# A change to a kernel

A Trainium2 kernel in Tile for eight cores. Each change is traced through the code before it is run; then its result is given, and at the end why.

## The inputs

From the reference program:

~~~python
kernel_name = 'mk_conv_preact_d2_conv_nchw128_fa776f'
_drawn_inputs = setup_float32
def setup_float32(seed: int = 0):
    np.random.seed(seed)
    _w = jnp.asarray
    def _rec_inputs():
        import jax
        import jax.numpy as jnp
        _gk = jax.random.key(0)
        x = -0.0003929 + 0.9999 * jax.random.normal(jax.random.fold_in(_gk, 1), (8, 128, 128, 128), jnp.float32)
        return x
    x = _rec_inputs()
    def _L0_conv_setup():
        import jax, jax.numpy as jnp
        import numpy as np
        HEADS = 4
        DIM_HEAD = 32
        DIM = 128
        HIDDEN = HEADS * DIM_HEAD
        key = jax.random.key(0)
        k1, k2, k3, k4 = jax.random.split(key, 4)
        B, C, H, W = (8, DIM, 128, 128)
        x = jax.random.normal(k1, (B, C, H, W), dtype=jnp.float32)
        w_qkv = jax.random.normal(k2, (3 * HIDDEN, DIM), dtype=jnp.float32) * (1.0 / np.sqrt(DIM))
        w_out = jax.random.normal(k3, (DIM, HIDDEN), dtype=jnp.float32) * (1.0 / np.sqrt(HIDDEN))
        b_out = jax.random.normal(k4, (DIM,), dtype=jnp.float32) * 0.01
        return {'x': x, 'w_qkv': w_qkv, 'w_out': w_out, 'b_out': b_out}
    _L0_conv_all = _L0_conv_setup()
    _L0_conv_in = {k: v for k, v in _L0_conv_all.items() if k in ('w_qkv', 'w_out', 'b_out', )}
    del _L0_conv_all
    def _L1_conv_setup():
        import jax, jax.numpy as jnp
        import numpy as np
        K = 3
        OUT = 128
        PAD = K // 2
        key = jax.random.key(0)
        k1, k2 = jax.random.split(key)
        x = jax.random.normal(k1, (32, 128, 56, 56), dtype=jnp.float32)
        weight = jax.random.normal(k2, (K * K * OUT, 128), dtype=jnp.float32) * 0.05
        return {'x': x, 'weight': weight}
    _L1_conv_all = _L1_conv_setup()
    _L1_conv_in = {k: v for k, v in _L1_conv_all.items() if k in ('weight', )}
    del _L1_conv_all
    return {
        "x": x,
        "L0_conv_w_qkv": _L0_conv_in["w_qkv"],
        "L0_conv_w_out": _L0_conv_in["w_out"],
        "L0_conv_b_out": _L0_conv_in["b_out"],
        "L1_conv_weight": _L1_conv_in["weight"],
    }
def setup_float32(seed=0):
    import zlib
    import numpy as np
    out = dict(_drawn_inputs(seed))
    spreads = {}
    factors = {'L0_conv_b_out': 6.295}
    for name, (base, spread) in spreads.items():
        noise = np.random.default_rng([zlib.crc32(name.encode()), seed]).standard_normal(out[name].shape)
        drawn = base * np.exp(spread * noise) if base else spread * noise
        out[name] = jnp.asarray(drawn.astype(out[name].dtype))
    for name, factor in factors.items():
        out[name] = (out[name] * factor).astype(out[name].dtype)
    return out
def setup_inputs():
    return {k: jnp.asarray(v).astype(jnp.bfloat16) for k, v in setup_float32(0).items()}
~~~

## The kernel

This version passes the check below.

~~~python
import numpy as np
import concourse.bass as bass
import concourse.tile as tile
from contextlib import ExitStack
from concourse import mybir
from concourse.libnrt import ArmIdentity
from concourse.kernels.custom_comms.operand import get_peer_info
F32 = mybir.dt.float32
BF = mybir.dt.bfloat16
I32 = mybir.dt.int32
ALU = mybir.AluOpType
ACTF = mybir.ActivationFunctionType
ENG = mybir.EngineType
G = 4
NR = G
R = 128 // G
PX = R * 128
CR = 8
NC = R // CR
CPX = CR * 128
NSLOT = 6
HW = 16384
def input_shard_spec():
    return {}
def _core_of_rank(arm, r):
    want = arm.logical - arm.logical % 8 + r
    base = int(arm) - int(arm) % 8
    for k in range(base, base + 8):
        a = ArmIdentity(k, n=128)
        if a.logical == want:
            return a
    raise AssertionError("no such core")
def kernel(tc, ins, outs):
    nc = tc.nc
    out = outs[0]
    x_in = ins["x"]
    wqkv, wout = ins["L0_conv_w_qkv"], ins["L0_conv_w_out"]
    bout, wconv = ins["L0_conv_b_out"], ins["L1_conv_weight"]
    eye = np.eye(128, dtype=np.float32)
    ga = np.kron(np.eye(32, dtype=np.float32), np.full((4, 4), 0.25, np.float32))
    msk = np.kron(np.eye(4, dtype=np.float32), np.ones((32, 32), np.float32))
    consts = nc.inline_tensor(np.concatenate([eye, ga, msk], 1), name="consts_k")
    import ml_dtypes
    eye_d = nc.inline_tensor(eye.astype(ml_dtypes.bfloat16), name="eye_k")
    edge = np.ones((8, 128, 4), np.float32)
    for r in range(8):
        edge[r, :, 0] = 0.0 if r % G == 0 else 1.0
        edge[r, :, 1] = 0.0 if r % G == G - 1 else 1.0
    edge[:, :, 2:4] = 1.0 - edge[:, :, 0:2]
    edges = nc.inline_tensor(edge, name="edges_k")
    pid = nc.partition_id()
    h = pid % G
    grp = pid // G
    es = ExitStack()
    with es:
        cst = es.enter_context(tc.sbuf_pool(name="cst", bufs=1))
        big = es.enter_context(tc.sbuf_pool(name="big", bufs=1))
        sm = es.enter_context(tc.sbuf_pool(name="sm", bufs=2))
        ps = es.enter_context(tc.psum_pool(name="ps", bufs=1))
        xs = []
        for k in range(NR):
            xk = big.tile([128, R + 2, 128], BF, name=f"x{k}")
            xs.append(xk)
        def load_x(k, parts):
            n = R // parts
            for j in range(parts):
                nc.sync.dma_start(out=xs[k][:, 1 + j * n:1 + (j + 1) * n, :],
                                  in_=x_in[bass.ds(grp * NR + k, 1), :, bass.ds(h * R + j * n, n), :].rearrange("b c h w -> c (b h) w"))
        def load_halo(k):
            for (row, dst) in (((h * R + 127) % 128, 0), ((h * R + R) % 128, R + 1)):
                nc.sync.dma_start(out=xs[k][:, dst, :],
                                  in_=x_in[bass.ds(grp * NR + k, 1), :, bass.ds(row, 1), :].rearrange("b c h w -> c (b h w)"))
        eyeb = cst.tile([128, 128], BF, name="eyeb")
        nc.scalar.dma_start(out=eyeb[:], in_=eye_d[:, :])
        load_x(0, 4)
        ct = cst.tile([128, 384], F32, name="ct")
        nc.scalar.dma_start(out=ct[:], in_=consts[:, :])
        wq_l = cst.tile([128, 3, 128], BF, name="wq_l")
        nc.scalar.dma_start(out=wq_l[:], in_=wqkv[:, :].rearrange("(t d) c -> d t c", t=3))
        load_x(1, 4)
        wo_l = cst.tile([128, 128], BF, name="wo_l")
        nc.scalar.dma_start(out=wo_l[:], in_=wout[:, :])
        bo = cst.tile([128, 1], BF, name="bo")
        nc.scalar.dma_start(out=bo[:], in_=bout[:].rearrange("(c o) -> c o", o=1))
        ed = cst.tile([128, 4], F32, name="ed")
        nc.sync.dma_start(out=ed[:], in_=edges[bass.ds(pid, 1), :, :].rearrange("a p f -> p (a f)"))
        load_halo(0)
        wc_l = cst.tile([128, 9, 128], BF, name="wc_l")
        def load_rest():
            nc.vector.memset(wc_l[:, 0, 0:1], 0.0)
            nc.vector.memset(xs[2][:, 1, 0:1], 0.0)
            nc.sync.dma_start(out=wc_l[:], in_=wconv[:, :].rearrange("(t o) i -> o t i", t=9))
            load_x(2, 4)
            load_halo(1)
            load_x(3, 4)
            load_halo(2)
            load_halo(3)
        eyef, gaf, mskf = ct[:, 0:128], ct[:, 128:256], ct[:, 256:384]
        onesf = cst.tile([128, 128], F32, name="onesf")
        nc.vector.memset(onesf[:], 1.0)
        xTs = []
        for i in range(2):
            xt = big.tile([128, R, 130], BF, name=f"xT{i}")
            nc.vector.memset(xt[:, :, 128:130], 1.0)
            xTs.append(xt)
        xTs = [xTs[k % 2] for k in range(NR)]
        wkT = cst.tile([128, 128], BF, name="wkT")
        wvT = cst.tile([128, 128], BF, name="wvT")
        woT = cst.tile([128, 128], BF, name="woT")
        wcT = cst.tile([128, 9, 128], BF, name="wcT")
        ws = cst.tile([128, 9, 128], BF, name="ws")
        bof = cst.tile([128, 1], F32, name="bof")
        ex1 = [big.tile([128, G, 130], F32, name=f"exa{k}") for k in range(NR)]
        ex2 = [big.tile([128, G, 130], F32, name=f"exb{k}") for k in range(NR)]
        land = [big.tile([128, 7, CPX], BF, name=f"land{s}") for s in range(NSLOT)]
        def weights_early():
            wt_ps = ps.tile([128, 8, 128], BF, name="wt_ps", tag="wk", bufs=3)
            nc.tensor.transpose(wt_ps[:, 0], wq_l[:, 1], eyeb[:])
            nc.vector.tensor_copy(out=wkT[:], in_=wt_ps[:, 0])
        def weights_mid():
            wt_ps = ps.tile([128, 8, 128], BF, name="wt_ps2", tag="wk", bufs=3)
            nc.tensor.transpose(wt_ps[:, 1], wq_l[:, 2], eyeb[:])
            nc.tensor.transpose(wt_ps[:, 2], wo_l[:], eyeb[:])
            nc.vector.tensor_copy(out=wvT[:], in_=wt_ps[:, 1])
            nc.vector.tensor_copy(out=woT[:], in_=wt_ps[:, 2])
            nc.vector.tensor_copy(out=bof[:], in_=bo[:])
        def weights_late(q):
            ctp = ps.tile([128, 8, 128], BF, name="ctp", tag="wk", bufs=3)
            for t in range(3):
                nc.tensor.transpose(ctp[:, t], wc_l[:, q * 3 + t], eyeb[:])
            nc.scalar.copy(out=wcT[:, q * 3:(q + 1) * 3], in_=ctp[:, 0:3])
        def weights_sums():
            wr = cst.tile([128, 3, 3, 128], F32, name="wr")
            wv4 = wcT[:].rearrange("p (a b) o -> p a b o", a=3)
            for (ry, a0, a1) in ((0, 1, 2), (1, 0, 1), (2, 0, 1)):
                nc.gpsimd.tensor_add(out=wr[:, ry], in0=wv4[:, a0], in1=wv4[:, a1])
                if ry == 1:
                    nc.gpsimd.tensor_add(out=wr[:, ry], in0=wr[:, ry], in1=wv4[:, 2])
            ws4 = ws[:].rearrange("p (a b) o -> p a b o", a=3)
            wtmp = cst.tile([128, 3, 128], F32, name="wtmp")
            nc.gpsimd.tensor_add(out=ws4[:, :, 0], in0=wr[:, :, 1], in1=wr[:, :, 2])
            nc.gpsimd.tensor_add(out=wtmp[:], in0=wr[:, :, 0], in1=wr[:, :, 1])
            nc.gpsimd.tensor_copy(out=ws4[:, :, 2], in_=wtmp[:])
            nc.gpsimd.tensor_add(out=ws4[:, :, 1], in0=wtmp[:], in1=wr[:, :, 2])
        st = [dict() for _ in range(NR)]
        def rsqrt16(v, tag):
            y = sm.tile([128, 1], F32, name="y0" + tag)
            nc.vector.tensor_scalar(out=y[:].bitcast(I32), in0=v[:].bitcast(I32), scalar1=-0.5, scalar2=float(0x5f3759df),
                                    op0=ALU.mult, op1=ALU.add)
            for i, c in enumerate((-3.0, -12.0)):
                u = sm.tile([128, 1], F32, name=f"u{i}" + tag)
                nc.vector.scalar_tensor_tensor(out=u[:], in0=y[:], scalar=v[:], in1=y[:], op0=ALU.mult, op1=ALU.mult)
                w = sm.tile([128, 1], F32, name=f"w{i}" + tag)
                nc.vector.scalar_tensor_tensor(out=w[:], in0=u[:], scalar=c, in1=y[:], op0=ALU.add, op1=ALU.mult)
                y = w
            return y
        def stage1(k):
            s = st[k]
            x, xT = xs[k], xTs[k]
            ng = R // 8
            tps = {}
            def t_(g, half):
                if half == 0:
                    tps[g] = ps.tile([128, 8, 128], BF, name="tp", tag="wk", bufs=3)
                for b in range(half * 4, half * 4 + 4):
                    nc.tensor.transpose(tps[g][:, b], x[:, 1 + g * 8 + b, :], eyeb[:])
                if half == 1:
                    if g % 2 == 1:
                        nc.scalar.copy(out=xT[:, g * 8:(g + 1) * 8, 0:128], in_=tps[g][:])
                    else:
                        nc.vector.tensor_copy(out=xT[:, g * 8:(g + 1) * 8, 0:128], in_=tps[g][:])
            def m_(g, half):
                if g == 0 and half == 0:
                    s["gram"] = ps.tile([128, 512], F32, name="gram", tag="acc", bufs=2)
                for b in range(half * 4, half * 4 + 4):
                    blk = g * 8 + b
                    nc.tensor.matmul(s["gram"][:, 0:129], lhsT=xT[:, blk, 0:128], rhs=xT[:, blk, 0:129],
                                     start=(blk == 0), stop=(blk == R - 1))
                if g == ng - 1 and half == 1:
                    nc.vector.tensor_copy(out=ex1[k][:, 0, 0:129], in_=s["gram"][:, 0:129])
            order = [(t_, 0)]
            for g in range(1, ng):
                order += [(t_, g), (m_, g - 1)]
            order += [(m_, ng - 1)]
            return [(lambda f=f, g=g, hf=hf: f(g, hf)) for f, g in order for hf in (0, 1)]
        def stats(k):
            s = st[k]
            def a_():
                gt = sm.tile([128, 129], F32, name="gt")
                nc.vector.tensor_reduce(out=gt[:], in_=ex1[k][:, :, 0:129].rearrange("p g f -> p f g"),
                                        axis=mybir.AxisListType.X, op=ALU.add)
                mE = sm.tile([128, 2], F32, name="mE")
                nc.vector.tensor_scalar(out=mE[:, 0:1], in0=gt[:, 128:129], scalar1=1.0 / HW, scalar2=None, op0=ALU.mult)
                junk = sm.tile([128, 128], F32, name="junk")
                nc.vector.tensor_tensor_reduce(out=junk[:], in0=gt[:, 0:128], in1=eyef, scale=1.0 / HW, scalar=0.0,
                                               op0=ALU.mult, op1=ALU.add, accum_out=mE[:, 1:2])
                s.update(gt=gt, mE=mE)
            def b_():
                mE = s["mE"]
                g1p = ps.tile([128, 512], F32, name="g1p", tag="ms", bufs=1)
                nc.tensor.matmul(g1p[:, 0:2], lhsT=gaf, rhs=mE[:], start=True, stop=True)
                g1 = sm.tile([128, 2], F32, name="g1")
                nc.vector.tensor_copy(out=g1[:], in_=g1p[:, 0:2])
                gsq = sm.tile([128, 1], F32, name="gsq")
                nc.vector.tensor_mul(out=gsq[:], in0=g1[:, 0:1], in1=g1[:, 0:1])
                ve = sm.tile([128, 1], F32, name="ve")
                nc.vector.scalar_tensor_tensor(out=ve[:], in0=g1[:, 1:2], scalar=1e-5, in1=gsq[:], op0=ALU.add, op1=ALU.subtract)
                y = rsqrt16(ve, "a")
                wkTs = sm.tile([128, 128], BF, name="wkTs")
                nc.vector.tensor_scalar(out=wkTs[:], in0=wkT[:], scalar1=y[:], scalar2=0.0625, op0=ALU.mult, op1=ALU.mult)
                r1 = sm.tile([128, 1], F32, name="r1")
                nc.vector.tensor_scalar(out=r1[:], in0=y[:], scalar1=0.0625, scalar2=None, op0=ALU.mult)
                s.update(g1=g1, r1=r1, wkTs=wkTs)
            return [a_, b_]
        def stats_late(k):
            s = st[k]
            def a_():
                mE, g1, r1 = s["mE"], s["g1"], s["r1"]
                dg = sm.tile([128, 3, 128], F32, name="dg", bufs=1)
                nc.vector.tensor_scalar(out=dg[:, 0], in0=eyef, scalar1=mE[:, 0:1], scalar2=None, op0=ALU.mult)
                nc.vector.tensor_scalar(out=dg[:, 1], in0=eyef, scalar1=g1[:, 0:1], scalar2=None, op0=ALU.mult)
                nc.vector.tensor_scalar(out=dg[:, 2], in0=eyef, scalar1=r1[:], scalar2=None, op0=ALU.mult)
                s["dg"] = dg
            def b_():
                mE, g1, r1, gt, dg = s["mE"], s["g1"], s["r1"], s["gt"], s["dg"]
                bcp = ps.tile([128, 512], F32, name="bcp", tag="ms", bufs=1)
                nc.tensor.matmul(bcp[:, 0:384], lhsT=onesf[:], rhs=dg[:].rearrange("p a b -> p (a b)"), start=True, stop=True)
                g1bc = sm.tile([128, 128], F32, name="g1bc")
                nc.scalar.copy(out=g1bc[:], in_=bcp[:, 128:256])
                wqs = sm.tile([128, 128], BF, name="wqs")
                nc.vector.tensor_tensor(out=wqs[:], in0=wq_l[:, 0], in1=bcp[:, 256:384], op=ALU.mult)
                covx = sm.tile([128, 130], F32, name="covx")
                junk2 = sm.tile([128, 128], F32, name="junk2")
                nc.vector.tensor_scalar(out=junk2[:], in0=bcp[:, 0:128], scalar1=mE[:, 0:1], scalar2=None, op0=ALU.mult)
                nc.vector.scalar_tensor_tensor(out=covx[:, 0:128], in0=gt[:, 0:128], scalar=1.0 / HW, in1=junk2[:],
                                               op0=ALU.mult, op1=ALU.subtract)
                nc.vector.tensor_sub(out=covx[:, 128:129], in0=mE[:, 0:1], in1=g1[:, 0:1])
                nc.vector.tensor_copy(out=covx[:, 129:130], in_=g1[:, 0:1])
                gb = sm.tile([128, 1], F32, name="gb")
                nc.vector.tensor_add(out=gb[:], in0=g1[:, 0:1], in1=bof[:])
                s.update(g1bc=g1bc, wqs=wqs, covx=covx, gb=gb)
            return [a_, b_]
        def stage2(k):
            s = st[k]
            x, xT = xs[k], xTs[k]
            ng = R // 4
            eTs = {}
            def k_(g):
                wkTs = s["wkTs"]
                kp = ps.tile([128, 4, 128], F32, name="kp", tag="wk", bufs=3)
                for b in range(4):
                    nc.tensor.matmul(kp[:, b], lhsT=x[:, 1 + g * 4 + b, :], rhs=wkTs[:], start=True, stop=True)
                eTs[g] = big.tile([128, 4, 128], BF, name="eT", bufs=4)
                nc.scalar.activation(out=eTs[g][:], in_=kp[:], func=ACTF.Exp)
            def a_(g):
                if g == 0:
                    s["pacc"] = ps.tile([128, 512], F32, name="pacc", tag="acc", bufs=2)
                for b in range(4):
                    blk = g * 4 + b
                    nc.tensor.matmul(s["pacc"][:, 0:129], lhsT=eTs[g][:, b], rhs=xT[:, blk, 0:129],
                                     start=(blk == 0), stop=(blk == R - 1))
                if g == ng - 1:
                    nc.vector.tensor_copy(out=ex2[k][:, 0, 0:129], in_=s["pacc"][:, 0:129])
            order = [(k_, 0), (k_, 1)]
            for g in range(2, ng):
                order += [(k_, g), (a_, g - 2)]
            order += [(a_, ng - 2), (a_, ng - 1)]
            return [(lambda f=f, g=g: f(g)) for f, g in order]
        def chain(k):
            s = st[k]
            def mt(n, dt=F32):
                return ps.tile([128, n], dt, name="mp", tag="ms", bufs=1)
            def c0():
                P = sm.tile([128, 129], F32, name="P")
                nc.vector.tensor_reduce(out=P[:], in_=ex2[k][:, :, 0:129].rearrange("p g f -> p f g"),
                                        axis=mybir.AxisListType.X, op=ALU.add)
                rS = sm.tile([128, 1], F32, name="rS")
                nc.vector.reciprocal(out=rS[:], in_=P[:, 128:129])
                pn = sm.tile([128, 128], BF, name="pn")
                nc.vector.scalar_tensor_tensor(out=pn[:], in0=P[:, 0:128], scalar=rS[:], in1=s["g1bc"][:],
                                               op0=ALU.mult, op1=ALU.subtract)
                s["pn"] = pn
            def c1():
                pnTp = mt(128, BF)
                nc.tensor.transpose(pnTp[:], s["pn"][:], eyeb[:])
                pnT = sm.tile([128, 128], BF, name="pnT")
                nc.vector.tensor_scalar(out=pnT[:], in0=pnTp[:], scalar1=s["r1"][:], scalar2=None, op0=ALU.mult)
                s["pnT"] = pnT
            def c2():
                cxp = mt(128)
                nc.tensor.matmul(cxp[:], lhsT=s["pnT"][:], rhs=wvT[:], start=True, stop=True)
                cx = sm.tile([128, 128], BF, name="cx")
                nc.vector.tensor_tensor(out=cx[:], in0=cxp[:], in1=mskf, op=ALU.mult)
                s["cx"] = cx
            def c3():
                up = mt(128)
                nc.tensor.matmul(up[:], lhsT=s["cx"][:], rhs=s["wqs"][:], start=True, stop=True)
                u = sm.tile([128, 128], BF, name="u")
                nc.vector.tensor_copy(out=u[:], in_=up[:])
                s["u"] = u
            def c4():
                u = s["u"]
                mp = mt(256)
                nc.tensor.matmul(mp[:, 0:128], lhsT=u[:], rhs=woT[:], start=True, stop=True)
                nc.tensor.matmul(mp[:, 128:256], lhsT=woT[:], rhs=u[:], start=True, stop=True)
                aT = sm.tile([128, 128], F32, name="aT")
                nc.vector.tensor_add(out=aT[:], in0=mp[:, 0:128], in1=eyef)
                a = sm.tile([128, 128], F32, name="a")
                nc.vector.tensor_add(out=a[:], in0=mp[:, 128:256], in1=eyef)
                ab = sm.tile([128, 128], BF, name="ab")
                nc.scalar.copy(out=ab[:], in_=a[:])
                s.update(a=a, aT=aT, ab=ab)
            def c5():
                a, aT, covx, gb = s["a"], s["aT"], s["covx"], s["gb"]
                acp = mt(130)
                nc.tensor.matmul(acp[:], lhsT=aT[:], rhs=covx[:], start=True, stop=True)
                s2 = sm.tile([128, 2], F32, name="s2")
                vc = sm.tile([128, 1], F32, name="vc")
                junk3 = sm.tile([128, 128], F32, name="junk3")
                nc.vector.tensor_tensor_reduce(out=junk3[:], in0=acp[:, 0:128], in1=a[:], scale=1.0, scalar=0.0,
                                               op0=ALU.mult, op1=ALU.add, accum_out=vc[:])
                nc.vector.tensor_add(out=s2[:, 0:1], in0=acp[:, 128:129], in1=gb[:])
                nc.vector.scalar_tensor_tensor(out=s2[:, 1:2], in0=s2[:, 0:1], scalar=s2[:, 0:1], in1=vc[:],
                                               op0=ALU.mult, op1=ALU.add)
                bp = sm.tile([128, 1], F32, name="bp")
                nc.vector.tensor_sub(out=bp[:], in0=gb[:], in1=acp[:, 129:130])
                s.update(s2=s2, bp=bp)
            def c6():
                bp = s["bp"]
                g2p = mt(2)
                nc.tensor.matmul(g2p[:], lhsT=gaf, rhs=s["s2"][:], start=True, stop=True)
                g2 = sm.tile([128, 2], F32, name="g2")
                nc.vector.tensor_copy(out=g2[:], in_=g2p[:])
                gsq = sm.tile([128, 1], F32, name="gsq2")
                nc.vector.tensor_mul(out=gsq[:], in0=g2[:, 0:1], in1=g2[:, 0:1])
                ve = sm.tile([128, 1], F32, name="ve2")
                nc.vector.scalar_tensor_tensor(out=ve[:], in0=g2[:, 1:2], scalar=1e-5, in1=gsq[:], op0=ALU.add, op1=ALU.subtract)
                y = rsqrt16(ve, "b")
                ar = sm.tile([128, 128], BF, name="ar")
                nc.vector.tensor_scalar(out=ar[:], in0=s["a"][:], scalar1=y[:], scalar2=0.0625, op0=ALU.mult, op1=ALU.mult)
                r2 = sm.tile([128, 1], F32, name="r2")
                nc.vector.tensor_scalar(out=r2[:], in0=y[:], scalar1=0.0625, scalar2=None, op0=ALU.mult)
                beta = sm.tile([128, 1], BF, name="beta")
                nc.vector.scalar_tensor_tensor(out=beta[:], in0=bp[:], scalar=g2[:, 0:1], in1=r2[:], op0=ALU.subtract, op1=ALU.mult)
                s.update(ar=ar, beta=beta)
                s["wp"] = sm.tile([128, 9, 128], BF, name="wp")
            wcf = wcT[:].rearrange("p t o -> p (t o)")
            def c7(q):
                ar, wp = s["ar"], s["wp"]
                wpf = wp[:].rearrange("p t o -> p (t o)")
                wpp = ps.tile([128, 384], F32, name="wpp", tag="wk", bufs=3)
                if q != 1:
                    nc.tensor.matmul(wpp[:], lhsT=ar[:], rhs=wcf[:, q * 384:(q + 1) * 384], start=True, stop=True)
                    nc.vector.tensor_copy(out=wpf[:, q * 384:(q + 1) * 384], in_=wpp[:])
                else:
                    for t in range(3):
                        nc.tensor.matmul(wpp[:, t * 128:(t + 1) * 128], lhsT=ar[:],
                                         rhs=wcf[:, 384 + t * 128:512 + t * 128], start=True, stop=(t != 1))
                        if t == 1:
                            nc.tensor.matmul(wpp[:, 128:256], lhsT=s["ab"][:], rhs=eyeb[:], start=False, stop=True)
                    nc.scalar.copy(out=wpf[:, q * 384:(q + 1) * 384], in_=wpp[:])
            def c8():
                bp, beta = s["bp"], s["beta"]
                b9p = mt(9)
                for t in range(9):
                    nc.tensor.matmul(b9p[:, t:t + 1], lhsT=ws[:, t], rhs=beta[:], start=True, stop=True)
                b9 = sm.tile([128, 3, 3], F32, name="b9")
                nc.vector.tensor_scalar(out=b9[:], in0=b9p[:].rearrange("p (a b) -> p a b", a=3), scalar1=bp[:],
                                        scalar2=None, op0=ALU.add)
                bd = sm.tile([128, 3, 3], F32, name="bd")
                for (ry, col) in ((0, 2), (2, 3)):
                    nc.vector.tensor_sub(out=bd[:, ry], in0=b9[:, ry], in1=b9[:, 1])
                    nc.vector.scalar_tensor_tensor(out=bd[:, ry], in0=bd[:, ry], scalar=ed[:, col:col + 1], in1=b9[:, 1],
                                                   op0=ALU.mult, op1=ALU.add)
                nc.vector.tensor_copy(out=bd[:, 1], in_=b9[:, 1])
                rb = sm.tile([128, 3, 128], F32, name="rb")
                nc.scalar.copy(out=rb[:, :, 1:127], in_=bd[:, :, 1:2].to_broadcast([128, 3, 126]))
                nc.scalar.copy(out=rb[:, :, 0:1], in_=bd[:, :, 0:1])
                nc.scalar.copy(out=rb[:, :, 127:128], in_=bd[:, :, 2:3])
                s["rb"] = rb
            def halo():
                nc.vector.tensor_scalar(out=xs[k][:, 0, :], in0=xs[k][:, 0, :], scalar1=ed[:, 0:1], scalar2=None, op0=ALU.mult)
                nc.vector.tensor_scalar(out=xs[k][:, R + 1, :], in0=xs[k][:, R + 1, :], scalar1=ed[:, 1:2], scalar2=None, op0=ALU.mult)
            def first():
                halo()
                c0()
            return [first, c1, c2, c3, c4, c5, c6, lambda: c7(1), lambda: c7(0), lambda: c7(2), c8]
        ys = {}
        taps = [(0, 0)] + [(dy, dx) for dy in (-1, 0, 1) for dx in (-1, 0, 1) if (dy, dx) != (0, 0)]
        def conv(k, c):
            s = st[k]
            x = xs[k]
            units = []
            for t in range(CR // 4):
                def u_(i, t=t):
                    r0 = c * CR + t * 4
                    if i == 0:
                        if t == 0:
                            ys[k, c] = big.tile([128, CPX], BF, name="y", bufs=4)
                        s["cp"] = ps.tile([128, 4, 128], F32, name="cp", tag="cv", bufs=2)
                    cp, wp, rb = s["cp"], s["wp"], s["rb"]
                    dy, dx = taps[i]
                    ca, cb = max(0, -dx), min(128, 128 - dx)
                    nc.tensor.matmul(cp[:, :, ca:cb], lhsT=wp[:, (dy + 1) * 3 + dx + 1],
                                     rhs=x[:, 1 + r0 + dy:5 + r0 + dy, ca + dx:cb + dx],
                                     start=(i == 0), stop=(i == 8))
                    if i == 8:
                        y3 = ys[k, c][:].rearrange("p (h w) -> p h w", w=128)
                        segs = [(0, 4, 1)]
                        if r0 == 0:
                            segs = [(0, 1, 0), (1, 4, 1)]
                        elif r0 == R - 4:
                            segs = [(0, 3, 1), (3, 4, 2)]
                        for (a0, a1, ry) in segs:
                            nc.vector.tensor_tensor(out=y3[:, t * 4 + a0:t * 4 + a1, :], in0=cp[:, a0:a1, :],
                                                    in1=rb[:, ry:ry + 1, :].to_broadcast([128, a1 - a0, 128]), op=ALU.add)
                units += [(lambda i=i, u_=u_: u_(i)) for i in range(9)]
            return units
        def run(units):
            for u in units:
                u()
        def merge(prim, sec):
            done = 0
            for i, u in enumerate(prim):
                u()
                while done < len(sec) and done * len(prim) < (i + 1) * len(sec):
                    sec[done]()
                    done += 1
            run(sec[done:])
        def send_ex(cc, ex, k, sem):
            for arm in tc.SwitchCoreId([ENG.Pool], n=128):
                rank = arm.logical % 8
                for j in range(1, G):
                    peer = get_peer_info(arm.pa, _core_of_rank(arm, rank ^ j).pa)
                    cc.remote_dma(ex[k][:, j, 0:129], ex[k][:, 0, 0:129], remote_sem=cc.sems[sem],
                                  pid=peer.peer_pid, routing_id=peer.peer_routing_id, dma_engine_mask=peer.peer_dma_mask)
            n = 16 * (min(G, 4) - 1) + (32 if G == 8 else 0)
            cc.wait_inc(cc.sems[sem], n, acquire=[ex[k][:, 1:G, :]])
        def step_no(k, c):
            return k * NC + c
        def out_rows(img, hh, c):
            r0 = hh * R + c * CR
            return out[img, :, r0:r0 + CR, :].rearrange("c h w -> c (h w)")
        relay = {0: (1,), 1: (2, 3, 4), 4: (5, 6, 7)}
        def send_y(cc, k, c):
            s = step_no(k, c)
            slot = s % NSLOT
            y = ys[k, c]
            for arm in tc.SwitchCoreId([ENG.Pool, ENG.SP], n=128):
                rank = arm.logical % 8
                def to(r):
                    return get_peer_info(arm.pa, _core_of_rank(arm, r).pa)
                if s >= NSLOT:
                    if rank != 0:
                        cc.wait_inc(cc.sems[CRED + slot], 8 if rank == 4 else 16, block_collective=True)
                    for r in relay.get(rank, ()):
                        peer = to(r)
                        cc.remote_sem_update(cc.sems[CRED + slot], pid=peer.peer_pid, routing_id=peer.peer_routing_id,
                                             dma_engine_mask=peer.peer_dma_mask,
                                             release=[land[slot][:, :, :]] if rank == 0 else [])
                if rank != 0:
                    peer = to(0)
                    cc.remote_dma(land[slot][:, rank - 1, :], y[:], remote_sem=cc.sems[OUT + slot],
                                  pid=peer.peer_pid, routing_id=peer.peer_routing_id, dma_engine_mask=peer.peer_dma_mask)
                else:
                    nc.sync.dma_start(out=out_rows(k, 0, c), in_=y[:])
                    cc.wait_inc(cc.sems[OUT + slot], 3 * 16 + 4 * 8, acquire=[land[slot][:, :, :]])
                    for r in range(1, 8):
                        nc.sync.dma_start(out=out_rows((r // G) * NR + k, r % G, c), in_=land[slot][:, r - 1, :])
        E1, E2 = 0, NR
        OUT = 2 * NR
        CRED = OUT + NSLOT
        allbuf = [e[:, :, :] for e in ex1 + ex2 + land]
        with tc.collective(replica_groups=[list(range(8))], shared_outs=allbuf, sems=CRED + NSLOT) as cc:
            with tc.manual_schedule(engines={ENG.PE, ENG.Activation, ENG.DVE}):
                run(stage1(0))
                send_ex(cc, ex1, 0, E1)
                weights_early()
                run(stage1(1))
                send_ex(cc, ex1, 1, E1 + 1)
                weights_mid()
                run(stats(0))
                load_rest()
                run(stage2(0))
                send_ex(cc, ex2, 0, E2)
                run(stats_late(0))
                run(stats(1))
                run(stage2(1))
                send_ex(cc, ex2, 1, E2 + 1)
                for q in range(3):
                    weights_late(q)
                weights_sums()
                merge(stage1(2), chain(0))
                send_ex(cc, ex1, 2, E1 + 2)
                run(stats_late(1))
                for k in range(NR):
                    for c in range(NC):
                        sec = []
                        if c == 0 and k >= 1 and k + 1 < NR:
                            sec = stage2(k + 1)
                        if c == 0 and k == 0 and NR > 3:
                            sec = stage1(3)
                        if c == 3 and k + 1 < NR:
                            sec = chain(k + 1)
                        if c == 1 and k + 2 < NR:
                            sec = sec + stats(k + 2)
                        if c == 2 and k + 2 < NR:
                            sec = sec + stats_late(k + 2)
                        merge(conv(k, c), sec)
                        send_y(cc, k, c)
                        if c == 0 and k >= 1 and k + 1 < NR:
                            send_ex(cc, ex2, k + 1, E2 + k + 1)
                        if c == 0 and k == 0 and NR > 3:
                            send_ex(cc, ex1, 3, E1 + 3)
~~~

## The check

Each version is built for the chip and then run in the instruction-level simulator with its race detector on. The run must end, and the outputs must be finite and agree with the reference within bounds. A version can fail by a data race, a semaphore race, a deadlock, NaN or inf, wrong values, a read of memory that it has not written, or a refusal by the build. The simulator fills memory that was never written with NaN and refuses most reads of bytes that still belong to an earlier tile. Tile gives a tile its slot at its first write; tiles of one tag take their slots in the order in which the code first writes them, while other ready work may be reordered; a deadlock over slots is found when the kernel is built. The race detector takes semaphore waits and drains, with what follows from them, as order. Queue order serves between TensorE's matmuls and transposes, except in the row-tile case below; on another engine it does not order a compute instruction's write after an earlier compute instruction's read, whatever the distance. It also counts as data races, when nothing orders them, two engines on one PSUM bank and 32-partition quadrant, reads included; two matmuls from different row tiles of one tiling mode into one bank and quadrant; and two Pool instructions in which different Q7 cores both read or both write the same 16 partitions, the cores being counted from each operand's start partition. A wait on an engine's compute instruction covers its earlier compute instructions. Most reads of SBUF or PSUM bytes last written under another tensor's name are refused, padding included.

## Change 1, to the kernel above

~~~diff
--- before.py
+++ after.py
@@ -86,13 +86,12 @@
         nc.sync.dma_start(out=ed[:], in_=edges[bass.ds(pid, 1), :, :].rearrange("a p f -> p (a f)"))
         load_halo(0)
         wc_l = cst.tile([128, 9, 128], BF, name="wc_l")
+        nc.scalar.dma_start(out=wc_l[:], in_=wconv[:, :].rearrange("(t o) i -> o t i", t=9))
+        load_x(2, 4)
         def load_rest():
-            nc.vector.memset(wc_l[:, 0, 0:1], 0.0)
-            nc.vector.memset(xs[2][:, 1, 0:1], 0.0)
-            nc.sync.dma_start(out=wc_l[:], in_=wconv[:, :].rearrange("(t o) i -> o t i", t=9))
-            load_x(2, 4)
+            nc.vector.memset(xs[3][:, 1, 0:1], 0.0)
+            load_x(3, 4)
             load_halo(1)
-            load_x(3, 4)
             load_halo(2)
             load_halo(3)
         eyef, gaf, mskf = ct[:, 0:128], ct[:, 128:256], ct[:, 256:384]
@@ -154,7 +153,7 @@
                 nc.vector.scalar_tensor_tensor(out=w[:], in0=u[:], scalar=c, in1=y[:], op0=ALU.add, op1=ALU.mult)
                 y = w
             return y
-        def stage1(k):
+        def stage1(k, on_act=(1, 3)):
             s = st[k]
             x, xT = xs[k], xTs[k]
             ng = R // 8
@@ -165,7 +164,7 @@
                 for b in range(half * 4, half * 4 + 4):
                     nc.tensor.transpose(tps[g][:, b], x[:, 1 + g * 8 + b, :], eyeb[:])
                 if half == 1:
-                    if g % 2 == 1:
+                    if g in on_act:
                         nc.scalar.copy(out=xT[:, g * 8:(g + 1) * 8, 0:128], in_=tps[g][:])
                     else:
                         nc.vector.tensor_copy(out=xT[:, g * 8:(g + 1) * 8, 0:128], in_=tps[g][:])
@@ -419,14 +418,15 @@
         def run(units):
             for u in units:
                 u()
-        def merge(prim, sec):
-            done = 0
+        def weave(prim, at):
             for i, u in enumerate(prim):
+                run(at.get(i, ()))
                 u()
-                while done < len(sec) and done * len(prim) < (i + 1) * len(sec):
-                    sec[done]()
-                    done += 1
-            run(sec[done:])
+            for i in sorted(at):
+                if i >= len(prim):
+                    run(at[i])
+        def spread(sec, first, step):
+            return {first + step * i: [u] for i, u in enumerate(sec)}
         def send_ex(cc, ex, k, sem):
             for arm in tc.SwitchCoreId([ENG.Pool], n=128):
                 rank = arm.logical % 8
@@ -475,40 +475,42 @@
             with tc.manual_schedule(engines={ENG.PE, ENG.Activation, ENG.DVE}):
                 run(stage1(0))
                 send_ex(cc, ex1, 0, E1)
-                weights_early()
-                run(stage1(1))
+                sa, sb = stats(0)
+                weave(stage1(1, on_act=(1, 2, 3)), {1: [weights_early], 4: [sa], 9: [sb]})
                 send_ex(cc, ex1, 1, E1 + 1)
-                weights_mid()
-                run(stats(0))
-                load_rest()
-                run(stage2(0))
+                la, lb = stats_late(0)
+                sa, sb = stats(1)
+                weave(stage2(0), {1: [load_rest, la], 3: [weights_mid], 4: [lb], 9: [sa], 13: [sb]})
                 send_ex(cc, ex2, 0, E2)
-                run(stats_late(0))
-                run(stats(1))
-                run(stage2(1))
+                ch = chain(0)
+                weave(stage1(2, on_act=(1, 2, 3)), {2: ch[0:1], 4: [lambda: weights_late(1)], 7: [lambda: weights_late(0)],
+                                                    9: [lambda: weights_late(2), weights_sums],
+                                                    11: ch[1:2], 14: ch[2:3]})
+                send_ex(cc, ex1, 2, E1 + 2)
+                weave(stage2(1), {1: ch[3:4], 4: ch[4:5], 8: ch[5:6], 12: ch[6:7]})
                 send_ex(cc, ex2, 1, E2 + 1)
-                for q in range(3):
-                    weights_late(q)
-                weights_sums()
-                merge(stage1(2), chain(0))
-                send_ex(cc, ex1, 2, E1 + 2)
-                run(stats_late(1))
+                run(ch[7:])
                 for k in range(NR):
+                    ch = chain(k + 1) if k + 1 < NR else []
                     for c in range(NC):
-                        sec = []
-                        if c == 0 and k >= 1 and k + 1 < NR:
-                            sec = stage2(k + 1)
-                        if c == 0 and k == 0 and NR > 3:
-                            sec = stage1(3)
-                        if c == 3 and k + 1 < NR:
-                            sec = chain(k + 1)
-                        if c == 1 and k + 2 < NR:
-                            sec = sec + stats(k + 2)
-                        if c == 2 and k + 2 < NR:
-                            sec = sec + stats_late(k + 2)
-                        merge(conv(k, c), sec)
+                        at = {}
+                        if c == 0 and k + 1 < NR:
+                            at = spread(stage2(k + 1) if k else stage1(3), 1, 1)
+                        if c == 1:
+                            if k + 1 < NR:
+                                la, lb = stats_late(k + 1)
+                                at = {1: [la], 4: [lb]}
+                            if k + 2 < NR:
+                                sa, sb = stats(k + 2)
+                                at.update({6: [sa], 11: [sb]})
+                        if c == 2 and ch:
+                            at = {0: ch[0:1], 8: ch[1:2], 11: ch[2:3], 14: ch[3:4], 17: ch[4:5]}
+                        if c == 3 and ch:
+                            at = {3: ch[5:6], 7: ch[6:7], 15: ch[7:8], 16: ch[8:9], 17: ch[9:]}
+                        weave(conv(k, c), at)
                         send_y(cc, k, c)
-                        if c == 0 and k >= 1 and k + 1 < NR:
-                            send_ex(cc, ex2, k + 1, E2 + k + 1)
-                        if c == 0 and k == 0 and NR > 3:
-                            send_ex(cc, ex1, 3, E1 + 3)
+                        if c == 0 and k + 1 < NR:
+                            if k:
+                                send_ex(cc, ex2, k + 1, E2 + k + 1)
+                            else:
+                                send_ex(cc, ex1, 3, E1 + 3)
~~~

### Trace

1. The hunks, in order.
 - Loads: `wc_l` is now filled on `nc.scalar` and `load_x(2, 4)` on sync, both before the collective. `load_rest` now has one memset, on `xs[3]`, then `load_x(3, 4)` and halos 1 to 3.
 - `stage1(k, on_act=(1, 3))`: selects which groups of the tag "wk" tile `tp` are copied to `xT` by ScalarE.
 - `merge` becomes `weave` and `spread`.
 - The head of the schedule is re-interleaved. This touches tags wk, acc, ms, the two-buffer `sm` tiles, and semaphores E1 and E2.
 - The main loop: stats_late and chain move between chunks.

2. Loads. Who writes `wc_l` before `weights_late` reads it? `nc.scalar.dma_start(out=wc_l[:], ...)` fills all of [128, 9, 128], so the removed memset held back time, not data. `xs[2]` rows 1 to 32 come from `load_x(2, 4)`: four DMAs of 8 rows. Its halo rows 0 and 33 come from `load_halo(2)`, first read in `chain(2)`. `xs[3]` gets one memset element, then an overlapping DMA on the same tile, which is a tracked write after write. `load_halo(1)` is issued in `load_rest`, and `chain(1)` first uses it at conv(0, 2). The Trainium skill's DMA page allows ACT as an issuing engine for plain copies. The `wc_l` load has 128 × 9 runs, 1152 in all, far under 65,535 per engine.

3. `on_act`. With ng = 4 the default (1, 3) equals the former `g % 2 == 1`. With (1, 2, 3) only group 0 goes to DVE. Each g still has exactly one copier, so `xT` columns 0:128 are complete. Column 128 is from the ones memset.

4. `weave` counts. stage1 has (1 + 6 + 1) × 2 = 16 units, stage2 has 2 + 12 + 2 = 16, and conv has 2 × 9 = 18. Head keys reach 14 at most. `spread(..., 1, 1)` gives keys 1 to 16, below 18. Chain has 11 entries: conv c == 2 runs indices 0 to 4, and c == 3 runs 5, 6, 7, 8 and `ch[9:]` (two). For `chain(0)`, indices 0, 1, 2 run in stage1(2), 3 to 6 in stage2(1), and `ch[7:]` afterwards. None is dropped or doubled, and no call to `merge` remains.

5. First producers, head. `weights_early` runs at unit 1 of stage1(1); `sb` at unit 9 reads `wkT`: written. `sa` at unit 4 reads `ex1[0][:, :, 0:129]`, for which `send_ex(cc, ex1, 0, E1)` with its acquire of rows 1:G was called first. stage2(0) unit 0 reads `wkTs` from `sb`. `weights_mid` at 3 writes `bof`, and `lb` at 4 reads it. Had the two keys been swapped, `gb` would read unwritten bytes; they are not. `sa` of image 1 at unit 9 reads `ex1[1]`, sent after stage1(1).

6. chain(0). `first` at unit 2 of stage1(2) reads `ex2[0]`, sent just before, and `g1bc` from `lb`. c1 uses `r1`, c2 `wvT`, c3 `wqs`, c4 `woT`, c5 `covx` and `gb`: all from stage2(0) or earlier. c7 needs all of `wcT`: `weights_late` 1, 0, 2 run at 4, 7, 9. c8 needs `ws`: `weights_sums` follows q = 2 at unit 9. All precede `run(ch[7:])`.

7. `xT` reuse. xT0: stage1(0), stage2(0), stage1(2), then stage2(2) at conv(1, 0). xT1: stage1(1), stage2(1), stage1(3) at conv(0, 0), then stage2(3) at conv(2, 0). Is stage2(1) now after stage1(2) a clash? Those use different buffers, and stage1(3) still follows stage2(1).

8. Two-buffer `sm` tiles: could the order demand a third live one?
 - `gt`, `mE`, `g1`: allocated by stats(k), last read in stats_late(k). stats(2) at conv(0, 1) units 6 and 11 takes image 0's slots, freed in stage2(0) unit 4. Image 1 is freed by `lb` at unit 4. stats(3) at conv(1, 1) needs image 1's slots: free.
 - `r1` lives to c1. r1(2) at conv(0, 1) needs r1(0), released in stage1(2) unit 11. r1(3) at conv(1, 1) needs r1(1), released at conv(0, 2) unit 8.
 - `wkTs(2)` needs stage2(0) over; `wkTs(3)` needs stage2(1): both over.
 - `g1bc`, `wqs`, `covx`, `gb`: stats_late(1) starts with chain(0) finished. `dg`, with one buffer, is consumed by `lb` before the next `la`.
 - `wp`, `rb`: chain(k + 1) writes the second slot while conv(k) reads the first.

9. PSUM. Tags take 3 + 2 + 1 + 2 = 8 banks, unchanged. Tag ms has one buffer, but every ms tile is written and fully read inside one unit, so order is simple. In stage1(2) tag wk goes tp0, tp1, ctp, tp2, ctp, ctp, tp3. At unit 7, tp2 is half filled while a `ctp` is opened; tp2 finishes at unit 7 itself and needs no new slot. In stage2(0), `wt_ps2` at unit 3 follows kp0 to kp2 and waits for the exp of kp0, which is earlier on ScalarE and depends on nothing later. Tag acc: one gram or pacc is open at a time. Interleaved accumulation groups sit in separate banks, so one group's `start` does not clear another's bits, as the Trainium skill's PSUM page requires.

10. Waits across cores. Order of the sends on Pool: ex1 0, ex1 1, ex2 0, ex1 2, ex2 1, then the y sends with ex1 3, ex2 2 and ex2 3 among them, the same on every core. Each E semaphore is used once. Nothing that ex1 2 needs waits on ex2 1; swapping these two makes no cycle. chain(2) now starts at conv(1, 2), one chunk earlier. It needs `ex2[2]`, sent after `send_y(1, 0)`, s = 4. Rank 0's Pool first waits OUT for y(1, 0), and that needs only conv(1, 0) on each core. chain(3) at conv(2, 2) needs `ex2[3]` after s = 8. Its slot 2 credit follows rank 0 storing s = 2, which is long past. `stats(3)` at conv(1, 1) needs `ex1[3]` after s = 0, below NSLOT, so no credit is taken. No cycle emerges.

11. `y` has 4 buffers: y(s) needs send s − 4 over, unchanged. `halo()` for image k + 1 touches `xs[k + 1]`, while conv(k) reads `xs[k]`.

12. Weighing. Arithmetic is unchanged apart from the copying engine. The riskiest new access is `lb` of image 0 reading `bof` right after it is written; `3: [weights_mid]` before `4: [lb]` closes it. Next is chain(2) reading `ex2[2]` one chunk after its send, closed by `send_ex(cc, ex2, k + 1, E2 + k + 1)` following conv(1, 0). No fault was found; the forecast is a pass, with residual doubt in slot order across so many interleavings.

Verdict before the run: it passes the check (chance of passing: 88 in 100).

### Result

The version passed the check.

## Why change 1 passed

A near version read memory that it had not written, or went out of bounds:

~~~text
concourse.bass_interp.WorkerFailure: Worker process crashed during simulation: 1 (exit code 1), 2 (exit code 1), 3 (exit code 1), 4 (exit code 1), 5 (exit code 1), 6 (exit code 1), 7 (exit code 1), 8 (exit code 1)
Worker 1 raised RuntimeError: Attempt to read data for sbuf tensor bof_156 (id: 25) accessed memory that's uninitialized
(The other workers' errors are in this exception's `raised`, and on stderr.)
~~~

From that version to this one:

~~~diff
--- before.py
+++ after.py
@@ -481,5 +481,5 @@
                 la, lb = stats_late(0)
                 sa, sb = stats(1)
-                weave(stage2(0), {1: [load_rest, la], 4: [lb], 7: [weights_mid], 9: [sa], 13: [sb]})
+                weave(stage2(0), {1: [load_rest, la], 3: [weights_mid], 4: [lb], 9: [sa], 13: [sb]})
                 send_ex(cc, ex2, 0, E2)
                 ch = chain(0)
~~~

The place that could break most easily is `bof`, because the new schedule moves both its writer and its first reader into one `weave`. Its only writer is `nc.vector.tensor_copy(out=bof[:], in_=bo[:])` in `weights_mid`. Its first reader is the `lb` of image 0, which computes `gb` with `in1=bof[:]`.

`weave` issues entries by ascending unit, through `run(at.get(i, ()))`. In `weave(stage2(0), {1: [load_rest, la], 3: [weights_mid], 4: [lb], 9: [sa], 13: [sb]})` the writer therefore comes first. The near version differs only there: it has `4: [lb], 7: [weights_mid]`. The read of `bof` was then issued before any write, so no dependency on the copy could exist, and the message names `bof_156` as uninitialized.

The deciding rule, that a read needs an earlier write of those bytes, is the check's own.

The other moved readers also follow their writers:
- `weights_early` at unit 1 precedes `sb` at 9, which reads `wkT`.
- `weights_late` at 4, 7 and 9, then `weights_sums`, precede `run(ch[7:])`.
- Each `send_ex` is called before the `stats` or `chain` unit that reads its rows, and its `acquire` makes those reads wait for the count.

On a chip. No chip run of this version is shown, and a pass in the simulator leaves that open.

The trace in hindsight. Step 5 decided it. It checked `weights_mid` at 3 against `lb` at 4 and stated that the swapped order would read unwritten bytes; the near version's run confirms this.

Step 10 has a false clause: "Rank 0's Pool first waits OUT for y(1, 0)". That `cc.wait_inc` lacks `block_collective=True`, so it executes nothing and holds no engine. Rank 0's later accesses of `land[slot]`, such as its output DMAs, wait for the count. Rank 0's send of `ex2[2]` is not held by it, so the conclusion of no cycle stands with more margin. The only `cc.wait_inc` calls that run as Pool waits are the credit waits on the other ranks, from s = 6 on.

The result settles the doubt of step 12 about slot order for this version in the build and simulator.

To carry over. When a change re-interleaves setup code by unit index, list for each moved reader the call that first writes each tile it reads, small constants such as a bias included, and confirm that the writer's index comes first.
